# A change to a kernel

A Trainium2 kernel in raw Bass. Each change is traced through the code before it is run; then its result is given, and at the end why.

## The inputs

The reference program's inputs, by name, type and shape:

~~~text
x: float32 [8, 128, 256]
ctx_1024: float32 [8, 128, 128]
L0_xattn_Wq: float32 [256, 2048]
L0_xattn_Wk: float32 [128, 2048]
L0_xattn_Wv: float32 [128, 2048]
L0_xattn_Wo: float32 [2048, 256]
L0_xattn_gq: float32 [128]
L0_xattn_gk: float32 [128]
L0_ffn_gate_W_packed: int32 [2048, 128]
L0_ffn_gate_scales: float32 [2048, 8]
L0_ffn_up_W_packed: int32 [2048, 128]
L0_ffn_up_scales: float32 [2048, 8]
L0_ffn_down_W_packed: int32 [256, 1024]
L0_ffn_down_scales: float32 [256, 64]
~~~

## The kernel

This version passes the check below. Parts that the changes do not touch are left out, as marked.

~~~python
from contextlib import ExitStack
import concourse.bass as bass
from concourse import mybir
from concourse.alu_op_type import AluOpType as ALU
ACT = mybir.ActivationFunctionType
AX_X = mybir.AxisListType.X
F32 = mybir.dt.float32
F16 = mybir.dt.float16
BF16 = mybir.dt.bfloat16
I32 = mybir.dt.int32
U16 = mybir.dt.uint16
P = 128
B, T, DIM = 8, 128, 256
CD = 128
H, D = 16, 128
INNER = H * D
MLP = 2048
BLK = 32
KD = DIM // P
HG = 4
NG = H // HG
NS = B * NG
CH = MLP // (2 * P)
HT = 512
EPS = 1e-5
S_X = 2.0 ** 8
S_W = 2.0 ** 10
S_C = 2.0 ** 7
S_M = 2.0 ** 10
S_Q = 2.0 ** 6
S_K = 2.0 ** 8
S_P = 2.0 ** 10
S_U = 2.0 ** 7
S_F = 2.0 ** 5
S_I = 2.0 ** 3
S_QQ = 2.0 ** 3
FP4_BIAS = 2.0 ** 14
def part(view, n, shape):
    names = "abcd"[:len(shape)]
    sizes = dict(zip(names, shape))
    return view[:, 0:n].rearrange(f"p ({' '.join(names)}) -> p {' '.join(names)}", **sizes)
def need(eng, sem, value):
    if value > 0:
        eng.wait_ge(sem, value)
def xattn_ffn(nc, x, ctx, ctx_t, wq, wk, wv_t, wo, gq, gk, packed, scales, out):
    with ExitStack() as stack:
        def sb(name, shape, dt):
            return stack.enter_context(nc.sbuf_tensor(name, shape, dt))
        def sem(name):
            return stack.enter_context(nc.semaphore(name))
        bank = [stack.enter_context(nc.psum_tensor(f"bank{i}", [P, 512], F32)) for i in range(8)]
# ... lines 52 to 55 left out
        wq_lo = sb("wq_lo", [P, KD, INNER], F16)
        wk_hi = sb("wk_hi", [P, INNER], F16)
        wk_lo = sb("wk_lo", [P, INNER], F16)
        ct_hi = sb("ct_hi", [P, B * T], F16)
        ct_lo = sb("ct_lo", [P, B * T], F16)
        cx_hi = sb("cx_hi", [P, B * CD], F16)
        cx_lo = sb("cx_lo", [P, B * CD], F16)
        m_hi = sb("m_hi", [P, H, DIM], F16)
        m_lo = sb("m_lo", [P, H, DIM], F16)
        ident = sb("ident", [P, P], F32)
        ones = sb("ones", [P, 1], F16)
        ones_b = sb("ones_b", [P, 1], BF16)
        zeros = sb("zeros", [P, P], F16)
        mhalf = sb("mhalf", [P, B], F32)
        gains = sb("gains", [P, 3], F32)
        NF = CH * 3 * DIM
        stage = sb("stage", [P, 2 * NF], F32)
        wq_f = part(stage[:, 0:4096], 4096, (KD, INNER))
        wk_f = stage[:, 4096:6144]
        wv_f = stage[:, 6144:8192]
        wo_f = stage[:, 8192:12288]
        codes = stage[:, 0:NF].bitcast(I32)
        scale_f = stage[:, NF:2 * NF]
        ffn = sb("ffn", [P, 4 * NF], F16)
        wf_hi = ffn[:, 0:2 * NF]
        wf_lo = ffn[:, 2 * NF:4 * NF]
        xn1 = ffn[:, 0:4096].bitcast(F32)
        ct_f = ffn[:, 4096:6144].bitcast(F32)
        cx_f = ffn[:, 6144:8192].bitcast(F32)
        q_ring = sb("q_ring", [P, 2, 2, 512], F16)
        k_ring = sb("k_ring", [P, 2, 2, 512], F16)
        u_ring = sb("u_ring", [P, 2, 2, 512], F16)
        pt_ring = sb("pt_ring", [P, 2, 2, 512], F16)
        q_sq = sb("q_sq", [P, 512], F32)
        q_sq_lo = sb("q_sq_lo", [P, 512], F16)
        k_sq = sb("k_sq", [P, HG, T], F32)
        kn = sb("kn", [P, 2, 512], F32)
        prob = sb("prob", [P, 2, 512], F32)
        pn = sb("pn", [P, 2, 512], F32)
        kms = sb("kms", [P, 4, HG], F32)
        kss = sb("kss", [P, 4, HG], F32)
        k_rstd = sb("k_rstd", [P, 4, HG], F32)
        qms = sb("qms", [P, 4, HG], F32)
        q_rstd = sb("q_rstd", [P, 4, HG], F32)
        neg_top = sb("neg_top", [P, 4, HG], F32)
        den = sb("den", [P, 4, HG], F32)
        rden = sb("rden", [P, 4, HG], F32)
        stats = sb("stats", [P, B, 6], F32)
        mean_var = sb("mean_var", [P, B, 2], F32)
        var_eps = sb("var_eps", [P, B], F32)
        rstd = sb("rstd", [P, B], F32)
        ln2_raw = sb("ln2_raw", [P, 6], F32)
        ln2_small = sb("ln2_small", [P, 4], F32)
        xn2 = sb("xn2", [P, DIM], F32)
        CW = 3 * DIM
        code16 = sb("code16", [P, CW], U16)
        sign16 = sb("sign16", [P, CW], U16)
        sc_hi = sb("sc_hi", [P, CW], BF16)
        sc_lo = sb("sc_lo", [P, CW], F16)
        q_sq_hi = q_sq[:, :].bitcast(BF16).rearrange("p (n two) -> p n two", two=2)[:, :, 1]
        def code_chunk(c):
            return codes[:, c * CW:c * CW + CW].bitcast(U16)
        x_in = [sem(f"x_in{i}") for i in range(2)]
        W_NAMES = ("ct_a", "wk0", "wq0", "wk1", "wq1", "wk2", "wq2", "wk3", "wq3", "cx_a", "ct_b", "cx_b",
                   "wv", "wo0", "wo1")
        w_in = {n: sem(f"{n}_in") for n in W_NAMES}
        gains_in, codes_in, scales_in = sem("gains_in"), sem("codes_in"), sem("scales_in")
        out_done = sem("out_done")
        const_done, gain_done = sem("const_done"), sem("gain_done")
        dve_self = sem("dve_self")
        pool_self = sem("pool_self")
        w_hi = sem("w_hi")
        lo_done = {n: sem(f"{n}_lo_done") for n in W_NAMES[:-3]}
        ln_var, ln_rstd, ln_norm = sem("ln_var"), sem("ln_rstd"), sem("ln_norm")
        ln_turned, ln_hi, ln_lo = sem("ln_turned"), sem("ln_hi"), sem("ln_lo")
        m_prod, m_hi_done, m_lo_done = sem("m_prod"), sem("m_hi_done"), sem("m_lo_done")
        k_proj, k_turned, q_proj, q_sumsq = sem("k_proj"), sem("k_turned"), sem("q_proj"), sem("q_sumsq")
        scores, p_turned, mixed, out_proj = sem("scores"), sem("p_turned"), sem("mixed"), sem("out_proj")
        k_squared, kt_hi, q_squared = sem("k_squared"), sem("kt_hi"), sem("q_squared")
        exps, pt_hi = sem("exps"), sem("pt_hi")
        k_summed, k_meansq, k_normed, kt_lo = sem("k_summed"), sem("k_meansq"), sem("k_normed"), sem("kt_lo")
        q_meansq, q_lo, topped, neg_topped = sem("q_meansq"), sem("q_lo"), sem("topped"), sem("neg_topped")
        q_sq_split = sem("q_sq_split")
        rden_done, pt_lo, u_hi, u_lo = sem("rden_done"), sem("pt_lo"), sem("u_hi"), sem("u_lo")
        residual = sem("residual")
        k_rstd_done, q_rstd_done, p_normed = sem("k_rstd_done"), sem("q_rstd_done"), sem("p_normed")
        coded, signed, joined = sem("coded"), sem("signed"), sem("joined")
        sc_hi_done, sc_lo_done = sem("sc_hi_done"), sem("sc_lo_done")
        hi_decoded, decoded = sem("hi_decoded"), sem("decoded")
        ln2_stats, ln2_mean, ln2_var, ln2_rstd = (sem(f"ln2_{n}") for n in ("stats", "mean", "var", "rstd"))
        ln2_norm, ln2_turned, ln2_hi, ln2_lo = (sem(f"ln2_{n}") for n in ("norm", "turned", "hi", "lo"))
        gate_up, gelued, hidden, h_hi, h_lo = (sem(n) for n in ("gate_up", "gelued", "hidden", "h_hi", "h_lo"))
        down, summed, y_done = sem("down"), sem("summed"), sem("y_done")
        def head_piece(w, g):
            return w[..., 512 * g:512 * g + 512]
        splits = [("ct_a", ct_f[:, 0:2 * T], ct_hi[:, 0:2 * T], ct_lo[:, 0:2 * T], S_C)]
        for g in range(NG):
            splits.append((f"wk{g}", head_piece(wk_f, g), head_piece(wk_hi, g), head_piece(wk_lo, g), S_W))
            splits.append((f"wq{g}", head_piece(wq_f, g), head_piece(wq_hi, g), head_piece(wq_lo, g), S_W))
        splits += [("cx_a", cx_f[:, 0:2 * CD], cx_hi[:, 0:2 * CD], cx_lo[:, 0:2 * CD], S_C),
                   ("ct_b", ct_f[:, 2 * T:], ct_hi[:, 2 * T:], ct_lo[:, 2 * T:], S_C),
                   ("cx_b", cx_f[:, 2 * CD:], cx_hi[:, 2 * CD:], cx_lo[:, 2 * CD:], S_C)]
        order = {piece[0]: n for n, piece in enumerate(splits)}
        GPSIMD_LOWS = ("wq2", "wq3")
        MG = H // 2
        FIRST, LAST = -3, NS + 4
        def valid(t):
            return 0 <= t < NS
        def batch_end(t):
            return 0 <= t < NS - NG and t % NG == NG - 1
        def heads(view):
            return view.rearrange("p (h n) -> p h n", h=HG)
        S_BANK, T_BANK, U_BANK, K_BANK, Q_BANK, O_BANK, R_BANK = (bank[0], bank[1]), *bank[2:8]
        M_BANK = (O_BANK, U_BANK)
        def top(t):
            return R_BANK[:, 8 + HG * (t % 2):8 + HG * (t % 2) + HG]
        LN_PARTS = [(0, 2), (2, 4), (4, 6), (6, 8)]
        def turn_view(s):
            b = S_BANK[(s - 1) % 2] if s < NS else R_BANK
            return b[:, 0:256].rearrange("p (k t) -> p k t", k=KD)
        def ln_view(n):
            if n == 0:
                return U_BANK[:, :].rearrange("p (k t) -> p k t", k=KD), slice(0, 2 * T)
            return turn_view(n + 1), slice(T * (n + 1), T * (n + 2))
        def ln2_view(b):
            return turn_view(NG * b + 10)
        def ln_slot(s):
            return s - 1 if 2 <= s < B else None
        TILES = [(c0 + dc, half, i) for c0 in range(0, CH, 2) for half in range(2) for dc in range(2)
                 for i in range(2)]
        NU = len(TILES)
        GATE, UP = (4, 5), (0, 1)
        SUM = (2, 3, 7, 6)
        def sum_tile(half, t):
            return bank[SUM[2 * half + t // 2]][:, DIM * (t % 2):DIM * (t % 2) + DIM]
        def first_tile(half):
            return next(u for u, x in enumerate(TILES) if x[1] == half)
        def last_tile(half):
            return max(u for u, x in enumerate(TILES) if x[1] == half)
        def slot_part(s):
            for c, base in ((0, 8), (1, 19), (2, 30)):
                if base <= s < base + 6:
                    return c, s - base
            return None
        def slot_weights(s):
            for c, base in ((0, 11), (1, 23)):
                if base <= s < base + 12:
                    return c, (s - base) // 2, (s - base) % 2
            return None
        PART_TILE = {3: 2, 4: 8, 5: 11, 6: 16, 7: 19}
        def tile_parts(u):
            for c, base in PART_TILE.items():
                if base <= u < base + 3:
                    return [(c, 2 * (u - base)), (c, 2 * (u - base) + 1)]
            return []
        block = stack.enter_context(nc.Block())
        @block.sync
        def _(sp):
            x_v = x.rearrange("(b t) n -> t b n", t=T)
            wo_v = wo.rearrange("(h d) n -> d h n", d=D)
            wq_v = wq.rearrange("(k p) n -> p k n", p=P)
            def load(name, dst, src):
                sp.dma_start(dst, src).then_inc(w_in[name], 16)
            def load_wk(g):
                load(f"wk{g}", head_piece(wk_f, g), head_piece(wk, g))
            def load_wq(g):
                load(f"wq{g}", head_piece(wq_f, g), head_piece(wq_v, g))
            def load_wo(i):
                load(f"wo{i}", part(wo_f[:, 2048 * i:2048 * i + 2048], 2048, (8, DIM)),
                     wo_v[:, 8 * i:8 * i + 8, :])
            load("ct_a", ct_f[:, 0:2 * T], ctx_t[:, 0:2 * T])
            load_wk(0)
            load_wq(0)
            load_wk(1)
            load_wq(1)
            load_wk(2)
            load("wv", wv_f, wv_t)
            load_wo(0)
            load_wq(2)
            load_wk(3)
            load_wq(3)
            sp.dma_start(x_sb[:, 2:B, :], x_v[:, 2:B, :]).then_inc(x_in[1], 16)
            cx_v = ctx.rearrange("(b t) c -> t b c", t=T)
            load("cx_a", part(cx_f, 2 * CD, (2, CD)), cx_v[:, 0:2, :])
            load_wo(1)
            load("ct_b", ct_f[:, 2 * T:], ctx_t[:, 2 * T:])
            load("cx_b", part(cx_f[:, 2 * CD:], (B - 2) * CD, (B - 2, CD)), cx_v[:, 2:B, :])
            for g in range(NG):
                sp.wait_ge(lo_done[f"wk{g}"], 1)
                sp.wait_ge(lo_done[f"wq{g}"], 1)
            sp.dma_start(codes, packed).then_inc(codes_in, 16)
            sp.wait_ge(m_prod, MG)
            for i in range(8):
                sp.dma_start(scale_f[16 * i:16 * i + 16, :],
                             scales[i:i + 1, :].broadcast_to([16, NF])).then_inc(scales_in, 16)
            out_v = out.rearrange("(b t) n -> t b n", t=T)
            for b in range(B):
                sp.wait_ge(y_done, b + 1)
                sp.dma_start(out_v[:, b, :], x_sb[:, b, :]).then_inc(out_done, 16)
            sp.wait_ge(out_done, 16 * B)
        @block.gpsimd
        def _(pool):
            nc.gpsimd.memset(ident[:, :], 0.0).then_inc(pool_self, 1)
            nc.gpsimd.memset(mhalf[:, :], -0.5).then_inc(pool_self, 1)
            nc.gpsimd.memset(ones[:, :], 1.0).then_inc(pool_self, 1)
            nc.gpsimd.memset(ones_b[:, :], 1.0).then_inc(pool_self, 1)
            nc.gpsimd.memset(zeros[:, :], 0.0).then_inc(pool_self, 1)
            pool.wait_ge(pool_self, 5)
            nc.gpsimd.affine_select(out=ident[:, :], in_=ident[:, :], compare_op=ALU.not_equal, fill=1.0,
                                    base=0, pattern=[[-1, P]], channel_multiplier=1).then_inc(const_done, 1)
            def ln_root(n):
                pool.wait_ge(ln_var, n + 1)
                a, b = LN_PARTS[n]
                nc.gpsimd.tensor_tensor(rstd[:, a:b], var_eps[:, a:b], mhalf[:, a:b], ALU.pow).then_inc(ln_rstd, 1)
            def ln_norm_tile(t):
                pool.wait_ge(ln_rstd, t // 2 + 1)
                nc.gpsimd.tensor_scalar(xn1[:, DIM * t:DIM * t + DIM], x_sb[:, t, :], mean_var[:, t, 0:1],
                                        rstd[:, t:t + 1], ALU.subtract, ALU.mult).then_inc(ln_norm, 1)
            def low(piece):
                name, src, hi, lo, _ = splits[order[piece]]
                pool.wait_ge(w_hi, order[piece] + 1)
                nc.gpsimd.tensor_tensor(lo, src, hi, ALU.subtract).then_inc(lo_done[name], 1)
            def normalise_weights(t):
                pool.wait_ge(rden_done, t + 1)
                need(pool, p_turned, t - 1)
                nc.gpsimd.tensor_tensor(
                    heads(pn[:, t % 2, :]), heads(prob[:, t % 2, :]),
                    rden[:, t % 4, :].unsqueeze(2).broadcast_to([P, HG, T]), ALU.mult).then_inc(p_normed, 1)
            def square_low(t):
                pool.wait_ge(q_squared, t + 1)
                need(pool, q_sumsq, t)
                nc.gpsimd.tensor_tensor(q_sq_lo[:, :], q_sq[:, :], q_sq_hi, ALU.subtract).then_inc(q_sq_split, 1)
            def key_root(t):
                pool.wait_ge(k_meansq, t + 1)
                nc.gpsimd.tensor_tensor(k_rstd[:, t % 4, :], kms[:, t % 4, :], mhalf[:, 0:HG],
                                        ALU.pow).then_inc(k_rstd_done, 1)
            def query_root(t):
                pool.wait_ge(q_meansq, t + 1)
                nc.gpsimd.tensor_tensor(q_rstd[:, t % 4, :], qms[:, t % 4, :], mhalf[:, 0:HG],
                                        ALU.pow).then_inc(q_rstd_done, 1)
            def ln2_root(b):
                pool.wait_ge(ln2_var, b + 1)
                nc.gpsimd.tensor_tensor(ln2_small[:, 3:4], ln2_small[:, 2:3], mhalf[:, 0:1],
                                        ALU.pow).then_inc(ln2_rstd, 1)
            def ln2_norm_tile(b):
                pool.wait_ge(ln2_rstd, b + 1)
                need(pool, ln2_turned, b)
                nc.gpsimd.tensor_scalar(xn2[:, :], x_sb[:, b, :], ln2_small[:, 0:1], ln2_small[:, 3:4],
                                        ALU.subtract, ALU.mult).then_inc(ln2_norm, 1)
            def weights(c, n, a=0, b=DIM):
                w, sc = ((wf_hi, sc_hi), (wf_lo, sc_lo))[n // 3]
                if n == 0 and a == 0:
                    if c == 0:
                        pool.wait_ge(ln_turned, B - 1)
                    pool.wait_ge(joined, 2 * c + 2)
                    pool.wait_ge(sc_hi_done, c + 1)
                if n == 3 and a == 0:
                    pool.wait_ge(sc_lo_done, c + 1)
                k = slice(DIM * (n % 3) + a, DIM * (n % 3) + b)
                mags = code_chunk(c).bitcast(F16).rearrange("p (two n) -> p two n", two=2)
                dst = w[:, c * 2 * CW:c * 2 * CW + 2 * CW].rearrange("p (two n) -> p two n", two=2)
                ins = nc.gpsimd.tensor_tensor(dst[:, :, k], mags[:, :, k],
                                              sc[:, k].unsqueeze(1).broadcast_to([P, 2, b - a]), ALU.mult)
                if n == 2 and b == DIM:
                    ins.then_inc(hi_decoded, 1)
                if n == 5 and b == DIM:
                    ins.then_inc(decoded, 1)
            ln_root(0)
            for s in range(FIRST, LAST):
                if valid(s - 1):
# ... lines 326 to 354 left out
        def _(act):
# ... lines 356 to 358 left out
            def split(piece):
                name, src, hi, lo, scale = splits[order[piece]]
                act.wait_ge(w_in[name], 16)
                ins = nc.scalar.activation(hi, src, ACT.Copy, scale=scale)
                if name in GPSIMD_LOWS:
                    ins = nc.scalar.activation(src, src, ACT.Copy, scale=scale)
                ins.then_inc(w_hi, 1)
            def ln_high(n):
                act.wait_ge(ln_turned, n + 1)
                src, t = ln_view(n)
                nc.scalar.activation(xt_hi[:, :, t], src, ACT.Copy, scale=S_X).then_inc(ln_hi, 1)
            def m_high(i):
                act.wait_ge(m_prod, i + 1)
                nc.scalar.activation(m_hi[:, 2 * i:2 * i + 2, :],
                                     M_BANK[i % 2][:, :].rearrange("p (h n) -> p h n", h=2),
                                     ACT.Copy, scale=S_M).then_inc(m_hi_done, 1)
            def weights_high(t):
                act.wait_ge(p_turned, t + 1)
                need(act, mixed, t - 1)
                nc.scalar.activation(pt_ring[:, t % 2, 0, :], T_BANK[:, :], ACT.Copy, scale=S_P).then_inc(pt_hi, 1)
            def mix_high(t):
                act.wait_ge(mixed, t + 1)
                need(act, out_proj, t - 1)
                nc.scalar.activation(u_ring[:, t % 2, 0, :], U_BANK[:, :], ACT.Copy,
                                     scale=S_U / (S_C * S_P)).then_inc(u_hi, 1)
            def exponentials(t):
                act.wait_ge(neg_topped, t + 1)
                need(act, p_normed, t - 1)
                for i in range(HG):
                    h = slice(T * i, T * i + T)
                    ins = nc.scalar.activation(prob[:, t % 2, h], S_BANK[t % 2][:, h], ACT.Exp,
                                               scale=q_rstd[:, t % 4, i:i + 1], bias=neg_top[:, t % 4, i:i + 1],
                                               accum_out=den[:, t % 4, i:i + 1])
                ins.then_inc(exps, 1)
            def keys_high(t):
                act.wait_ge(k_turned, t + 1)
                need(act, scores, t - 1)
                nc.scalar.activation(k_ring[:, t % 2, 0, :], T_BANK[:, :], ACT.Copy, scale=S_K).then_inc(kt_hi, 1)
            def square_keys(t):
                act.wait_ge(k_proj, t + 1)
                need(act, k_summed, t)
                nc.scalar.activation(k_sq[:, :, :].rearrange("p h d -> p (h d)"), K_BANK[:, :],
                                     ACT.Square, scale=1.0 / (S_W * S_C)).then_inc(k_squared, 1)
            def queries_high(t):
                act.wait_ge(q_proj, t + 1)
                need(act, scores, t - 1)
                nc.scalar.activation(q_ring[:, t % 2, 0, :], Q_BANK[:, :], ACT.Copy,
                                     scale=gains[:, 2:3])
            def square_queries(t):
                act.wait_ge(q_proj, t + 1)
                need(act, q_sumsq, t)
                nc.scalar.activation(q_sq[:, :], Q_BANK[:, :], ACT.Square,
                                     scale=S_QQ / (S_W * S_X)).then_inc(q_squared, 1)
            def ln2_high(b):
                act.wait_ge(ln2_turned, b + 1)
                nc.scalar.activation(xt_hi[:, :, T * b:T * b + T], ln2_view(b), ACT.Copy,
                                     scale=S_X).then_inc(ln2_hi, 1)
            def scales_high(c):
                if c == 0:
                    act.wait_ge(scales_in, 16 * 8)
                need(act, hi_decoded, c)
                need(act, sc_lo_done, c)
                nc.scalar.activation(sc_hi[:, :], scale_f[:, c * CW:c * CW + CW], ACT.Copy,
                                     scale=S_F * FP4_BIAS).then_inc(sc_hi_done, 1)
            def gelu(u):
                act.wait_ge(gate_up, u + 1)
                if u < 2:
                    act.wait_ge(p_normed, NS - 1 + u)
                else:
                    act.wait_ge(hidden, u - 1)
                nc.scalar.activation(prob[:, u % 2, :], bank[GATE[u % 2]][:, :], ACT.Gelu_apprx_tanh,
                                     scale=1.0 / (S_F * S_X)).then_inc(gelued, 1)
            def hidden_high(u):
                act.wait_ge(hidden, u + 1)
                if u < 2:
                    act.wait_ge(mixed, NS - 1 + u)
                else:
                    act.wait_ge(down, u - 1)
                nc.scalar.activation(pt_ring[:, u % 2, 0, :], bank[UP[u % 2]][:, :], ACT.Copy).then_inc(h_hi, 1)
            for piece in ("ct_a", "wk0", "wq0", "wk1"):
                split(piece)
# ... lines 440 to 496 left out
        def _(dve):
            link_n = [0]
            def link(ins):
                link_n[0] += 1
                ins.then_inc(dve_self, 1)
                dve.wait_ge(dve_self, link_n[0])
            def ln_stats(n):
                a, b = LN_PARTS[n]
                dve.wait_ge(x_in[min(n, 1)], 16)
                for i in range(a, b):
                    ins = nc.vector.bn_stats(stats[:, i, :], x_sb[:, i, :])
                link(ins)
                for i in range(a, b):
                    ins = nc.vector.bn_aggr(mean_var[:, i, :], stats[:, i, :])
                link(ins)
                nc.vector.tensor_scalar(var_eps[:, a:b], mean_var[:, a:b, 1], EPS, None, ALU.add).then_inc(ln_var, 1)
            def ln_norm_tile(t):
                dve.wait_ge(ln_rstd, 1)
                nc.vector.tensor_scalar(xn1[:, DIM * t:DIM * t + DIM], x_sb[:, t, :], mean_var[:, t, 0:1],
                                        rstd[:, t:t + 1], ALU.subtract, ALU.mult).then_inc(ln_norm, 1)
            def ln_low(n):
                dve.wait_ge(ln_hi, n + 1)
                src, t = ln_view(n)
                nc.vector.scalar_tensor_tensor(out=xt_lo[:, :, t], in0=src, scalar=S_X, in1=xt_hi[:, :, t],
                                               op0=ALU.mult, op1=ALU.subtract).then_inc(ln_lo, 1)
            def split(piece):
                name, src, hi, lo, scale = splits[order[piece]]
                dve.wait_ge(w_hi, order[piece] + 1)
                nc.vector.scalar_tensor_tensor(out=lo, in0=src, scalar=scale, in1=hi, op0=ALU.mult,
                                               op1=ALU.subtract).then_inc(lo_done[name], 1)
            def m_low(i):
                dve.wait_ge(m_hi_done, i + 1)
                nc.vector.scalar_tensor_tensor(
                    out=m_lo[:, 2 * i:2 * i + 2, :], in0=M_BANK[i % 2][:, :].rearrange("p (h n) -> p h n", h=2),
                    scalar=S_M, in1=m_hi[:, 2 * i:2 * i + 2, :], op0=ALU.mult,
                    op1=ALU.subtract).then_inc(m_lo_done, 1)
            q_c2 = (float(D) ** -0.5 / (S_Q * S_K)) ** 2
            k_c2 = (1.0 / (S_W * S_C)) ** 2
            def normalise_keys(t):
                dve.wait_ge(k_rstd_done, t + 1)
                need(dve, k_turned, t - 1)
                nc.vector.tensor_tensor(heads(kn[:, t % 2, :]), heads(K_BANK[:, :]),
                                        k_rstd[:, t % 4, :].unsqueeze(2).broadcast_to([P, HG, D]),
                                        ALU.mult).then_inc(k_normed, 1)
            def row_tops(t):
                dve.wait_ge(scores, t + 1)
                dve.wait_ge(q_sumsq, t + 1)
                nc.vector.reduce_max(top(t), heads(S_BANK[t % 2][:, :]), AX_X).then_inc(topped, 1)
            def negate_tops(t):
                dve.wait_ge(topped, t + 1)
                dve.wait_ge(q_rstd_done, t + 1)
                nc.vector.scalar_tensor_tensor(out=neg_top[:, t % 4, :], in0=top(t), scalar=-1.0,
                                               in1=q_rstd[:, t % 4, :], op0=ALU.mult,
                                               op1=ALU.mult).then_inc(neg_topped, 1)
            def row_sums(t):
                dve.wait_ge(exps, t + 1)
                nc.vector.reciprocal(rden[:, t % 4, :], den[:, t % 4, :]).then_inc(rden_done, 1)
            def weights_low(t):
                dve.wait_ge(pt_hi, t + 1)
                nc.vector.scalar_tensor_tensor(out=pt_ring[:, t % 2, 1, :], in0=T_BANK[:, :], scalar=S_P,
                                               in1=pt_ring[:, t % 2, 0, :], op0=ALU.mult,
                                               op1=ALU.subtract).then_inc(pt_lo, 1)
            def queries_low(t):
                dve.wait_ge(q_squared, t + 1)
                nc.vector.scalar_tensor_tensor(out=q_ring[:, t % 2, 1, :], in0=Q_BANK[:, :], scalar=gains[:, 2:3],
                                               in1=q_ring[:, t % 2, 0, :], op0=ALU.mult,
                                               op1=ALU.subtract).then_inc(q_lo, 1)
            def sum_keys(t):
                dve.wait_ge(k_squared, t + 1)
                nc.vector.reduce_sum(kss[:, t % 4, :], k_sq[:, :, :], AX_X).then_inc(k_summed, 1)
            def key_means(t):
                dve.wait_ge(k_summed, t + 1)
                nc.vector.tensor_scalar(kms[:, t % 4, :], kss[:, t % 4, :], 1.0 / (D * k_c2), EPS / k_c2,
                                        ALU.mult, ALU.add).then_inc(k_meansq, 1)
            def keys_low(t):
                dve.wait_ge(kt_hi, t + 1)
                nc.vector.scalar_tensor_tensor(out=k_ring[:, t % 2, 1, :], in0=T_BANK[:, :], scalar=S_K,
                                               in1=k_ring[:, t % 2, 0, :], op0=ALU.mult,
                                               op1=ALU.subtract).then_inc(kt_lo, 1)
            def mix_low(t):
                dve.wait_ge(u_hi, t + 1)
                nc.vector.scalar_tensor_tensor(out=u_ring[:, t % 2, 1, :], in0=U_BANK[:, :],
                                               scalar=S_U / (S_C * S_P), in1=u_ring[:, t % 2, 0, :],
                                               op0=ALU.mult, op1=ALU.subtract).then_inc(u_lo, 1)
            def query_means(t):
                dve.wait_ge(q_sumsq, t + 1)
                nc.vector.tensor_scalar(qms[:, t % 4, :], R_BANK[:, 0:HG], 1.0 / (D * q_c2 * S_QQ * S_QQ),
                                        EPS / q_c2, ALU.mult, ALU.add).then_inc(q_meansq, 1)
            def add_attention(b):
                dve.wait_ge(out_proj, NG * b + NG)
                nc.vector.scalar_tensor_tensor(out=x_sb[:, b, :], in0=O_BANK[:, 0:DIM], scalar=1.0 / (S_M * S_U),
                                               in1=x_sb[:, b, :], op0=ALU.mult, op1=ALU.add).then_inc(residual, 1)
            def ln2_moments(b):
                dve.wait_ge(residual, b + 1)
                nc.vector.bn_stats(ln2_raw[:, :], x_sb[:, b, :]).then_inc(ln2_stats, 1)
            def ln2_variance(b):
                dve.wait_ge(ln2_stats, b + 1)
                need(dve, ln2_norm, b)
                nc.vector.bn_aggr(ln2_small[:, 0:2], ln2_raw[:, :]).then_inc(ln2_mean, 1)
                dve.wait_ge(ln2_mean, b + 1)
                nc.vector.tensor_scalar(ln2_small[:, 2:3], ln2_small[:, 1:2], EPS, None,
                                        ALU.add).then_inc(ln2_var, 1)
            def ln2_low(b):
                dve.wait_ge(ln2_hi, b + 1)
                cols = slice(T * b, T * b + T)
                nc.vector.scalar_tensor_tensor(out=xt_lo[:, :, cols], in0=ln2_view(b), scalar=S_X,
                                               in1=xt_hi[:, :, cols], op0=ALU.mult,
                                               op1=ALU.subtract).then_inc(ln2_lo, 1)
            def signs(c, n):
                need(dve, joined, 2 * c + n)
                mask, up = ((0x08, 12), (0x80, 8))[n]
                nc.vector.tensor_scalar(sign16[:, :], code16[:, :], mask, up, ALU.bitwise_and,
                                        ALU.logical_shift_left)
            def magnitude(c, n):
                mask, up = ((0x07, 9), (0x70, 5))[n]
                nc.vector.tensor_scalar(code_chunk(c)[:, CW * n:CW * n + CW], code16[:, :], mask, up,
                                        ALU.bitwise_and, ALU.logical_shift_left).then_inc(signed, 1)
            def join(c, n):
                dve.wait_ge(signed, 2 * c + n + 1)
                dst = code_chunk(c)[:, CW * n:CW * n + CW]
                nc.vector.tensor_tensor(dst, dst, sign16[:, :], ALU.bitwise_or).then_inc(joined, 1)
            def decode(c, n):
# ... lines 619 to 629 left out
                else:
                    dve.wait_ge(sc_hi_done, c + 1)
                    need(dve, decoded, c)
                    nc.vector.scalar_tensor_tensor(out=sc_lo[:, :], in0=scale_f[:, c * CW:c * CW + CW],
                                                   scalar=S_F * FP4_BIAS, in1=sc_hi[:, :], op0=ALU.mult,
                                                   op1=ALU.subtract).then_inc(sc_lo_done, 1)
            def hide(u):
                dve.wait_ge(gelued, u + 1)
                up = bank[UP[u % 2]]
                nc.vector.scalar_tensor_tensor(out=up[:, :], in0=up[:, :], scalar=S_I / (S_F * S_X),
                                               in1=prob[:, u % 2, :], op0=ALU.mult,
                                               op1=ALU.mult).then_inc(hidden, 1)
            def hidden_low(u):
                dve.wait_ge(h_hi, u + 1)
                nc.vector.tensor_tensor(pt_ring[:, u % 2, 1, :], bank[UP[u % 2]][:, :], pt_ring[:, u % 2, 0, :],
                                        ALU.subtract).then_inc(h_lo, 1)
            def finish(half):
                for t in range(4):
                    dve.wait_ge(summed, 2 * half + t // 2 + 1)
                    b = 4 * half + t
                    nc.vector.scalar_tensor_tensor(out=x_sb[:, b, :], in0=sum_tile(half, t),
                                                   scalar=1.0 / (S_F * S_I), in1=x_sb[:, b, :],
                                                   op0=ALU.mult, op1=ALU.add).then_inc(y_done, 1)
            ln_stats(0)
            split("ct_a")
            ln_norm_tile(0)
            ln_norm_tile(1)
            split("wk0")
            split("wq0")
            dve.wait_ge(gains_in, 32)
            nc.vector.scalar_tensor_tensor(out=gains[:, 2:3], in0=gains[:, 0:1], scalar=S_Q / (S_W * S_X),
                                           in1=gains[:, 1:2], op0=ALU.mult, op1=ALU.mult).then_inc(gain_done, 1)
            for s in range(FIRST, LAST):
                if batch_end(s - 5):
                    add_attention((s - 5) // NG)
                if valid(s + 2):
                    normalise_keys(s + 2)
                if valid(s - 2):
                    weights_low(s - 2)
                if valid(s):
                    row_tops(s)
                if valid(s + 1):
                    queries_low(s + 1)
                if valid(s):
                    negate_tops(s)
                if valid(s + 3):
                    sum_keys(s + 3)
                if batch_end(s - 6):
                    ln2_variance((s - 6) // NG)
                if valid(s + 3):
                    key_means(s + 3)
                if ln_slot(s):
                    ln_low(ln_slot(s))
                if batch_end(s - 7):
                    ln2_low((s - 7) // NG)
                if valid(s + 2):
                    keys_low(s + 2)
                part_s = slot_part(s)
                if part_s:
                    decode(*part_s)
                if valid(s - 3):
                    mix_low(s - 3)
                if batch_end(s - 5):
                    ln2_moments((s - 5) // NG)
                if valid(s):
                    row_sums(s)
                if valid(s + 1):
                    query_means(s + 1)
                if s == -3:
                    ln_low(0)
                    split("wk1")
                if s == -2:
                    split("wq1")
                    m_low(0)
                    m_low(1)
                    split("wk2")
                    ln_stats(1)
                if s == -1:
                    split("wk3")
                    m_low(2)
                    m_low(3)
                if s == 0:
                    m_low(4)
                    m_low(5)
                    split("cx_a")
                if s == 1:
                    m_low(6)
                    m_low(7)
                if s in (2, 4):
                    ln_stats(s // 2 + 1)
                if s == 3:
                    split("ct_b")
                if s == 5:
                    split("cx_b")
                if s == NS + 1:
                    hide(0)
                    hidden_low(0)
                if s == NS + 2:
                    hide(1)
                    hidden_low(1)
            add_attention(B - 1)
# ... lines 731 to 746 left out
        def _(pe):
            def three(dst, a, b, first=True, last=True):
                (a_hi, a_lo), (b_hi, b_lo) = a, b
                nc.tensor.matmul(dst, a_hi, b_hi, start=first, stop=False)
                nc.tensor.matmul(dst, a_hi, b_lo, start=False, stop=False)
                return nc.tensor.matmul(dst, a_lo, b_hi, start=False, stop=last)
            def ln_turn(n):
                dst, t = ln_view(n)
                tiles = range(t.start // T, t.stop // T)
                pe.wait_ge(ln_norm, tiles[-1] + 1)
                if n:
                    pe.wait_ge(exps, n + 1)
                for k in range(KD):
                    for j, b in enumerate(tiles):
                        ins = nc.tensor.transpose(dst[:, k, T * j:T * j + T],
                                                  xn1[:, DIM * b + P * k:DIM * b + P * k + P], ident[:, :])
                ins.then_inc(ln_turned, 1)
            def m_product(i):
                if i >= 2:
                    pe.wait_ge(m_lo_done, i - 1)
                pe.wait_ge(w_in["wv"], 16)
                pe.wait_ge(w_in["wo0" if i < 4 else "wo1"], 16)
                for t in range(2):
                    h = 2 * i + t
                    ins = nc.tensor.matmul(M_BANK[i % 2][:, DIM * t:DIM * t + DIM],
                                           wv_f[:, CD * h:CD * h + CD], wo_f[:, DIM * h:DIM * h + DIM],
                                           start=True, stop=True)
                ins.then_inc(m_prod, 1)
            def ln2_turn(b):
                pe.wait_ge(ln2_norm, b + 1)
                need(pe, ln2_lo, b)
                if b < B - 2:
                    pe.wait_ge(exps, NG * b + 10)
                else:
                    pe.wait_ge(neg_topped, NS)
                for k in range(KD):
                    ins = nc.tensor.transpose(ln2_view(b)[:, k, :],
                                              xn2[:, :].rearrange("p (f two) -> p two f", two=2)[:, k, :],
                                              ident[:, :])
                ins.then_inc(ln2_turned, 1)
            def turn_weights(t):
                pe.wait_ge(p_normed, t + 1)
                if valid(t + 3):
                    pe.wait_ge(kt_lo, t + 4)
                else:
                    pe.wait_ge(kt_lo, NS)
                    pe.wait_ge(pt_lo, t)
                for i in range(HG):
                    h = slice(T * i, T * i + T)
                    ins = nc.tensor.transpose(T_BANK[:, h], pn[:, t % 2, h], ident[:, :])
                ins.then_inc(p_turned, 1)
            def turn_keys(t):
                pe.wait_ge(k_normed, t + 1)
                need(pe, kt_lo, t)
                need(pe, pt_lo, t - 3)
                for i in range(HG):
                    h = slice(T * i, T * i + T)
                    ins = nc.tensor.transpose(T_BANK[:, h], kn[:, t % 2, h], ident[:, :])
                ins.then_inc(k_turned, 1)
            def score(t):
                pe.wait_ge(q_lo, t + 1)
                pe.wait_ge(kt_lo, t + 1)
                need(pe, exps, t - 1)
                if ln_slot(t - 1):
                    pe.wait_ge(ln_lo, ln_slot(t - 1) + 1)
                if batch_end(t - 8):
                    pe.wait_ge(ln2_lo, (t - 8) // NG + 1)
                r = t % 2
                for i in range(HG):
                    h = slice(T * i, T * i + T)
                    ins = three(S_BANK[r][:, h], (q_ring[:, r, 0, h], q_ring[:, r, 1, h]),
                                (k_ring[:, r, 0, h], k_ring[:, r, 1, h]))
                ins.then_inc(scores, 1)
            def mix(t):
                pe.wait_ge(pt_lo, t + 1)
                need(pe, u_lo, t)
                if t == 0:
                    pe.wait_ge(lo_done["cx_a"], 1)
                    pe.wait_ge(m_lo_done, MG)
                if t == 2 * NG:
                    pe.wait_ge(lo_done["cx_b"], 1)
                c = slice(CD * (t // NG), CD * (t // NG) + CD)
                three(U_BANK[:, :], (cx_hi[:, c], cx_lo[:, c]),
                      (pt_ring[:, t % 2, 0, :], pt_ring[:, t % 2, 1, :])).then_inc(mixed, 1)
            def project_keys(t):
                need(pe, k_normed, t)
                need(pe, k_squared, t)
                b, g = t // NG, t % NG
                if t < NG:
                    pe.wait_ge(lo_done[f"wk{g}"], 1)
                if t in (0, 2 * NG):
                    pe.wait_ge(lo_done["ct_b" if t else "ct_a"], 1)
                c, w = slice(T * b, T * b + T), slice(512 * g, 512 * g + 512)
                three(K_BANK[:, :], (ct_hi[:, c], ct_lo[:, c]), (wk_hi[:, w], wk_lo[:, w])).then_inc(k_proj, 1)
            def project_out(t):
                pe.wait_ge(u_lo, t + 1)
# ... lines 843 to 845 left out
                if g == 0:
                    need(pe, residual, b)
                for i in range(HG):
                    h = slice(T * i, T * i + T)
                    ins = three(O_BANK[:, 0:DIM], (u_ring[:, t % 2, 0, h], u_ring[:, t % 2, 1, h]),
                                (m_hi[:, HG * g + i, :], m_lo[:, HG * g + i, :]),
                                g == 0 and i == 0, g == NG - 1 and i == HG - 1)
                ins.then_inc(out_proj, 1)
            def project_queries(t):
# ... lines 855 to 861 left out
                c = slice(T * b, T * b + T)
                for i in range(HG):
                    w = slice(D * (HG * g + i), D * (HG * g + i) + D)
                    for k in range(KD):
                        ins = three(Q_BANK[:, T * i:T * i + T], (wq_hi[:, k, w], wq_lo[:, k, w]),
                                    (xt_hi[:, k, c], xt_lo[:, k, c]), k == 0, k == KD - 1)
                ins.then_inc(q_proj, 1)
            def sum_queries(t):
                pe.wait_ge(q_sq_split, t + 1)
                need(pe, q_meansq, t)
                need(pe, neg_topped, t)
                for i in range(HG):
                    h = slice(T * i, T * i + T)
                    nc.tensor.matmul(R_BANK[:, i:i + 1], q_sq_hi[:, h], ones_b[:, :], start=True, stop=False)
                    ins = nc.tensor.matmul(R_BANK[:, i:i + 1], q_sq_lo[:, h], ones[:, :], start=False, stop=True)
                ins.then_inc(q_sumsq, 1)
            def gates_and_ups(u):
                c, half, i = TILES[u]
                if u == 0:
                    pe.wait_ge(ln2_lo, B // 2)
                    pe.wait_ge(k_normed, NS)
                    pe.wait_ge(exps, NS - 1)
                elif u == 1:
                    pe.wait_ge(q_lo, NS)
                    pe.wait_ge(q_squared, NS)
                    pe.wait_ge(exps, NS)
                else:
                    pe.wait_ge(gelued, u - 1)
# ... lines 890 to 964 left out
def kernel(**inputs):
# ... lines 966 to 969 left out
    def columns(w):
        return w.T.reshape(w.shape[1], CH, P, 2).transpose(0, 1, 3, 2).reshape(w.shape[1], CH, 2 * P)
# ... lines 972 to 991 left out
    args = [nc.dram_tensor(n, v.shape, mybir.dt.from_np(v.dtype), kind="ExternalInput").ap()
            for n, v in arrays.items()]
    out = nc.dram_tensor("out", (B * T, DIM), F32, kind="ExternalOutput").ap()
# ... lines 995 to 998 left out
~~~

## The check

Each version is built for the chip and then run in the instruction-level simulator with its race detector on. The run must end, and the outputs must be finite and agree with the reference within bounds. A version can fail by a data race, a semaphore race, a deadlock, NaN or inf, wrong values, a read of memory that it has not written, or a refusal by the build. The simulator fills memory that was never written with NaN and refuses most reads of bytes that still belong to an earlier tile.

## Change 1, to the kernel above

~~~diff
--- before.py
+++ after.py
@@ -88,7 +88,7 @@
         pt_ring = sb("pt_ring", [P, 2, 2, 512], F16)
         q_sq = sb("q_sq", [P, 512], F32)
         q_sq_lo = sb("q_sq_lo", [P, 512], F16)
-        k_sq = sb("k_sq", [P, HG, T], F32)
+        k_sq = sb("k_sq", [P, HG, T + 1], F32)
         kn = sb("kn", [P, 2, 512], F32)
         prob = sb("prob", [P, 2, 512], F32)
         pn = sb("pn", [P, 2, 512], F32)
@@ -124,6 +124,7 @@
         const_done, gain_done = sem("const_done"), sem("gain_done")
         dve_self = sem("dve_self")
         pool_self = sem("pool_self")
+        eps_set = sem("eps_set")
         w_hi = sem("w_hi")
         lo_done = {n: sem(f"{n}_lo_done") for n in W_NAMES[:-3]}
         ln_var, ln_rstd, ln_norm = sem("ln_var"), sem("ln_rstd"), sem("ln_norm")
@@ -258,6 +259,7 @@
             nc.gpsimd.memset(ident[:, :], 0.0).then_inc(pool_self, 1)
             nc.gpsimd.memset(mhalf[:, :], -0.5).then_inc(pool_self, 1)
             nc.gpsimd.memset(ones[:, :], 1.0).then_inc(pool_self, 1)
+            nc.gpsimd.memset(k_sq[:, :, T:T + 1], EPS).then_inc(eps_set, 1)
             nc.gpsimd.memset(ones_b[:, :], 1.0).then_inc(pool_self, 1)
             nc.gpsimd.memset(zeros[:, :], 0.0).then_inc(pool_self, 1)
             pool.wait_ge(pool_self, 5)
@@ -276,18 +278,18 @@
                 pool.wait_ge(w_hi, order[piece] + 1)
                 nc.gpsimd.tensor_tensor(lo, src, hi, ALU.subtract).then_inc(lo_done[name], 1)
             def normalise_weights(t):
-                pool.wait_ge(rden_done, t + 1)
+                pool.wait_ge(exps, t + 1)
                 need(pool, p_turned, t - 1)
                 nc.gpsimd.tensor_tensor(
                     heads(pn[:, t % 2, :]), heads(prob[:, t % 2, :]),
-                    rden[:, t % 4, :].unsqueeze(2).broadcast_to([P, HG, T]), ALU.mult).then_inc(p_normed, 1)
+                    den[:, t % 4, :].unsqueeze(2).broadcast_to([P, HG, T]), ALU.mult).then_inc(p_normed, 1)
             def square_low(t):
                 pool.wait_ge(q_squared, t + 1)
                 need(pool, q_sumsq, t)
                 nc.gpsimd.tensor_tensor(q_sq_lo[:, :], q_sq[:, :], q_sq_hi, ALU.subtract).then_inc(q_sq_split, 1)
             def key_root(t):
-                pool.wait_ge(k_meansq, t + 1)
-                nc.gpsimd.tensor_tensor(k_rstd[:, t % 4, :], kms[:, t % 4, :], mhalf[:, 0:HG],
+                pool.wait_ge(k_summed, t + 1)
+                nc.gpsimd.tensor_tensor(k_rstd[:, t % 4, :], kss[:, t % 4, :], mhalf[:, 0:HG],
                                         ALU.pow).then_inc(k_rstd_done, 1)
             def query_root(t):
                 pool.wait_ge(q_meansq, t + 1)
@@ -393,12 +395,13 @@
             def keys_high(t):
                 act.wait_ge(k_turned, t + 1)
                 need(act, scores, t - 1)
-                nc.scalar.activation(k_ring[:, t % 2, 0, :], T_BANK[:, :], ACT.Copy, scale=S_K).then_inc(kt_hi, 1)
+                nc.scalar.activation(k_ring[:, t % 2, 0, :], T_BANK[:, :], ACT.Copy,
+                                     scale=S_K / (S_W * S_C)).then_inc(kt_hi, 1)
             def square_keys(t):
                 act.wait_ge(k_proj, t + 1)
                 need(act, k_summed, t)
-                nc.scalar.activation(k_sq[:, :, :].rearrange("p h d -> p (h d)"), K_BANK[:, :],
-                                     ACT.Square, scale=1.0 / (S_W * S_C)).then_inc(k_squared, 1)
+                nc.scalar.activation(k_sq[:, :, 0:T], heads(K_BANK[:, :]),
+                                     ACT.Square, scale=float(D) ** -0.5 / (S_W * S_C)).then_inc(k_squared, 1)
             def queries_high(t):
                 act.wait_ge(q_proj, t + 1)
                 need(act, scores, t - 1)
@@ -531,7 +534,6 @@
                     scalar=S_M, in1=m_hi[:, 2 * i:2 * i + 2, :], op0=ALU.mult,
                     op1=ALU.subtract).then_inc(m_lo_done, 1)
             q_c2 = (float(D) ** -0.5 / (S_Q * S_K)) ** 2
-            k_c2 = (1.0 / (S_W * S_C)) ** 2
             def normalise_keys(t):
                 dve.wait_ge(k_rstd_done, t + 1)
                 need(dve, k_turned, t - 1)
@@ -548,9 +550,6 @@
                 nc.vector.scalar_tensor_tensor(out=neg_top[:, t % 4, :], in0=top(t), scalar=-1.0,
                                                in1=q_rstd[:, t % 4, :], op0=ALU.mult,
                                                op1=ALU.mult).then_inc(neg_topped, 1)
-            def row_sums(t):
-                dve.wait_ge(exps, t + 1)
-                nc.vector.reciprocal(rden[:, t % 4, :], den[:, t % 4, :]).then_inc(rden_done, 1)
             def weights_low(t):
                 dve.wait_ge(pt_hi, t + 1)
                 nc.vector.scalar_tensor_tensor(out=pt_ring[:, t % 2, 1, :], in0=T_BANK[:, :], scalar=S_P,
@@ -563,14 +562,13 @@
                                                op1=ALU.subtract).then_inc(q_lo, 1)
             def sum_keys(t):
                 dve.wait_ge(k_squared, t + 1)
+                if t == 0:
+                    dve.wait_ge(eps_set, 1)
                 nc.vector.reduce_sum(kss[:, t % 4, :], k_sq[:, :, :], AX_X).then_inc(k_summed, 1)
-            def key_means(t):
-                dve.wait_ge(k_summed, t + 1)
-                nc.vector.tensor_scalar(kms[:, t % 4, :], kss[:, t % 4, :], 1.0 / (D * k_c2), EPS / k_c2,
-                                        ALU.mult, ALU.add).then_inc(k_meansq, 1)
             def keys_low(t):
                 dve.wait_ge(kt_hi, t + 1)
-                nc.vector.scalar_tensor_tensor(out=k_ring[:, t % 2, 1, :], in0=T_BANK[:, :], scalar=S_K,
+                nc.vector.scalar_tensor_tensor(out=k_ring[:, t % 2, 1, :], in0=T_BANK[:, :],
+                                               scalar=S_K / (S_W * S_C),
                                                in1=k_ring[:, t % 2, 0, :], op0=ALU.mult,
                                                op1=ALU.subtract).then_inc(kt_lo, 1)
             def mix_low(t):
@@ -676,8 +674,6 @@
                     sum_keys(s + 3)
                 if batch_end(s - 6):
                     ln2_variance((s - 6) // NG)
-                if valid(s + 3):
-                    key_means(s + 3)
                 if ln_slot(s):
                     ln_low(ln_slot(s))
                 if batch_end(s - 7):
@@ -691,8 +687,6 @@
                     mix_low(s - 3)
                 if batch_end(s - 5):
                     ln2_moments((s - 5) // NG)
-                if valid(s):
-                    row_sums(s)
                 if valid(s + 1):
                     query_means(s + 1)
                 if s == -3:
~~~

### Trace

1. Diff, in order.
 - `k_sq` grows to `[P, HG, T + 1]`, 2048 to 2064 bytes per partition.
 - New semaphore `eps_set`, and a Pool memset of `k_sq[:, :, T:T + 1]` to EPS.
 - `normalise_weights`: its wait moves from `rden_done` to `exps`, its second operand from `rden` to `den`; the op stays `ALU.mult`.
 - `key_root`: its wait moves to `k_summed`, its source to `kss`.
 - `keys_high`, `keys_low`: scale becomes `S_K / (S_W * S_C)`.
 - `square_keys`: output `k_sq[:, :, 0:T]`, scale `float(D) ** -0.5 / (S_W * S_C)`.
 - `k_c2`, `row_sums`, `key_means` and both calls go; `sum_keys(0)` gains a wait on `eps_set`.

2. Space and operands. The growth is 16 bytes. `heads(K_BANK[:, :])` is `[P, 4, 128]`, matching `k_sq[:, :, 0:T]`, since T = D = 128. ScalarE may read PSUM, and the fp32 output goes to SBUF. Pool touches only SBUF in its memset, in `kss` and in `den`.

3. Does `sum_keys` read an unwritten column? `reduce_sum(kss[:, t % 4, :], k_sq[:, :, :], AX_X)` now takes 129 elements per head. Columns 0 to 127 come from `square_keys(t)` through `k_squared >= t + 1`. Column 128 is written once by Pool. DVE waits `eps_set >= 1` at t = 0, before the first reduce, and its later reduces are issued after that wait. ScalarE never writes column 128 again, so the constant survives every trip.

4. Does the added memset upset `pool_self`? It increments `eps_set`, so five memsets still increment `pool_self`, and `pool.wait_ge(pool_self, 5)` still means those five. `eps_set` has one increment and one wait value.

5. Key arithmetic. Before, `kms = kss/(D*k_c2) + EPS/k_c2`, whose power of -0.5 is the true reciprocal root divided by `S_W * S_C`. `K_BANK` carries `S_W * S_C`, so `kn` was the normalised key. Now the squared scale makes the sum mean(k²), and column 128 adds EPS; `k_rstd` is the true reciprocal root and `kn` is larger by 2^17. `keys_high` and `keys_low` both divide by 2^17. The scaled high piece has the old magnitude, and the low piece subtracts the same scaled value. The key side is algebraically unchanged.

6. `kss` is now read by another engine. Can `sum_keys(4)` overwrite slot 0 before `key_root(0)` reads it? At s = 1 DVE runs `normalise_keys(3)`, waiting `k_rstd_done >= 4`, before `sum_keys(4)`. Four roots are complete, including `key_root(0)`. At the last trip, t = 31, `sum_keys(31)` follows `normalise_keys(30)`, which requires 31 roots; slot 3 was last read by root 27. Closed. The read after write is `pool.wait_ge(k_summed, t + 1)`.

7. Waits removed with `key_means` and `row_sums`: DVE on `k_summed`, DVE on `exps`. Their products `kms`, `k_meansq`, `rden`, `rden_done` have no remaining printed reader or waiter. Does another ring lean on DVE's wait for `exps`? `neg_top` slot t%4 is rewritten by `negate_tops(t + 4)`, behind `row_tops(t + 4)`, which waits `scores >= t + 5`; `score(t + 4)` waits `exps >= t + 3`, so exponentials(t) is finished. `q_rstd` slot t%4 is rewritten by `query_root(t + 4)`, after `query_means(t + 4)`, which DVE issues at s = t + 3 after `row_tops(t + 3)`; that implies `exps >= t + 2`. Both orders remain.

8. `den` on Pool. `exponentials(t)` writes four columns and puts `exps` on the last ACTIVATE; the Trainium skill gives ScalarE a strict FIFO queue. Pool waits `exps >= t + 1`. Reuse of slot t%4 by exponentials(t + 4) needs `p_normed >= t + 3`, past normalise_weights(t). No early overwrite, and no cycle: `exps(t)` needs only `p_normed >= t - 1`.

9. What does the new multiplication compute? `accum_out=den[...]` is the sum of the exponentials along each head's 128 keys; the Trainium skill says the accumulator output adds the results along the free dimension. It is a sum and not its inverse. The old path formed `reciprocal(rden, den)` and multiplied by it. The new line is `den[:, t % 4, :]...broadcast_to([P, HG, T]), ALU.mult`, so `pn = e * den` where it was `e / den`. Each row is too large by den².

10. Is that undone later? `weights_high` keeps `scale=S_P`, `mix_high` keeps `S_U / (S_C * S_P)`, and `add_attention` keeps `1.0 / (S_M * S_U)`. None divides by a per-row sum, and den varies by row and head, so no constant could. In t = 0, t = 15 and t = 31 alike, the row sum of `pn` is den² where it should be 1. The residual `x_sb` receives this error through `add_attention`, and the output starts from that `x_sb` in `finish`.

11. Does it overflow first? `pt_ring` is F16 and holds 1024 * e * den; with e at most 1, it stays under 65504 while den is under about 64. For scores of about unit spread over 128 keys, the top is near 2.5 and den is near 17, giving about 17000. `u_ring` holds 128 times the mix; with a weight norm around 40 and contexts of unit size that is near 5500 typically. Flat rows, with den in the thirties, reach a spread of about 17000, still several spreads below the limit. Inputs are not printed, so inf is possible but less likely than large finite values. The second norm then rescales the rows and keeps the later layers finite.

12. Hidden parts, among others: `downs` is left out, and `decode`, `gates_and_ups`, `kernel`, `project_out` and `project_queries` are partly left out; the finding does not rest on them.

13. Weighing. The key rewrite, its constant column and the moved waits close. The softmax multiplied by its own sum is wrong on every schedule, in all 32 slots. The forecast is finite wrong values, with overflow to inf or NaN in the F16 rings as the runner-up.

Verdict before the run: it gives wrong values (chance of passing: 3 in 100).

### Result

The version produced NaN or inf.

~~~text
NonfiniteError: u_ring has 7027 nonfinite elements, 10.72235107421875%
~~~

## Trying a fix

Step 9 found this fault; step 11 named its overflow. The 7027 elements are 10.722% of 65536, one `[P, 512]` F16 piece of `u_ring`, the ring filled from the oversized mix. The repair must make the Pool instruction divide by `den`, keeping `row_sums` and `rden_done` out.

~~~diff
--- before.py
+++ after.py
@@ -283,5 +283,5 @@
                 nc.gpsimd.tensor_tensor(
                     heads(pn[:, t % 2, :]), heads(prob[:, t % 2, :]),
-                    den[:, t % 4, :].unsqueeze(2).broadcast_to([P, HG, T]), ALU.mult).then_inc(p_normed, 1)
+                    den[:, t % 4, :].unsqueeze(2).broadcast_to([P, HG, T]), ALU.divide).then_inc(p_normed, 1)
             def square_low(t):
                 pool.wait_ge(q_squared, t + 1)
~~~

Each row of `pn` again sums to one, so the existing scales in `weights_high` and `mix_high` fit F16. The subtracted row top keeps `den` near one or above, so no division by zero arises. Operands, waits and space stay as they are, and the key path closes. The remaining risk is that the build or simulator refuses a divide on Pool, or that an unprinted line holds another fault; a pass is likely. Chance of passing: 90 in 100.

The patched version was refused by the build.

~~~text
AssertionError: tensor_tensor on nc.gpsimd: divide with in0 dt.float32, in1 dt.float32 and out dt.float32 has no Pool-engine datapath: with a floating-point out the Pool engine runs only pow, or add, subtract and mult on floating-point inputs (neuron-cc: NCC_IBIR766 "the Pool engine only supports pow/add/subtract/mult for float TensorTensor", or NCC_IXCG966 / NCC_IXCG083 when in0 is a 32- or 64-bit integer); use nc.vector.tensor_tensor
  line 989, in kernel: xattn_ffn(nc, *args, out)
  line 257, in xattn_ffn: @block.gpsimd
  line 328, in _: normalise_weights(s - 1)
  line 283, in normalise_weights: nc.gpsimd.tensor_tensor(
~~~

### A second try, on top of the first

The first cause was right, but its patch fell short. `normalise_weights` issues `nc.gpsimd.tensor_tensor` with fp32 inputs and output, and the message allows Pool only pow, add, subtract and mult there, so divide is refused at build and nothing ran. The inverse of `den` must come from an allowed operation. Pool already takes reciprocal roots with `ALU.pow`; an exponent of minus one gives the inverse, and `ALU.mult` can then apply it. Both must stay in this Pool function, because its call stands in a left-out line and `row_sums` is to stay out. The product reads what the power wrote, so a wait on `rden_done` goes between. The exponent takes over the bytes of `kms`, which no printed line uses any more, and gets its own semaphore.

~~~diff
--- before.py
+++ after.py
@@ -93,5 +93,5 @@
         prob = sb("prob", [P, 2, 512], F32)
         pn = sb("pn", [P, 2, 512], F32)
-        kms = sb("kms", [P, 4, HG], F32)
+        minus_one = sb("minus_one", [P, HG], F32)
         kss = sb("kss", [P, 4, HG], F32)
         k_rstd = sb("k_rstd", [P, 4, HG], F32)
@@ -126,4 +126,5 @@
         pool_self = sem("pool_self")
         eps_set = sem("eps_set")
+        minus_one_set = sem("minus_one_set")
         w_hi = sem("w_hi")
         lo_done = {n: sem(f"{n}_lo_done") for n in W_NAMES[:-3]}
@@ -261,4 +262,5 @@
             nc.gpsimd.memset(ones[:, :], 1.0).then_inc(pool_self, 1)
             nc.gpsimd.memset(k_sq[:, :, T:T + 1], EPS).then_inc(eps_set, 1)
+            nc.gpsimd.memset(minus_one[:, :], -1.0).then_inc(minus_one_set, 1)
             nc.gpsimd.memset(ones_b[:, :], 1.0).then_inc(pool_self, 1)
             nc.gpsimd.memset(zeros[:, :], 0.0).then_inc(pool_self, 1)
@@ -281,7 +283,12 @@
                 pool.wait_ge(exps, t + 1)
                 need(pool, p_turned, t - 1)
+                if t == 0:
+                    pool.wait_ge(minus_one_set, 1)
+                nc.gpsimd.tensor_tensor(rden[:, t % 4, :], den[:, t % 4, :], minus_one[:, :],
+                                        ALU.pow).then_inc(rden_done, 1)
+                pool.wait_ge(rden_done, t + 1)
                 nc.gpsimd.tensor_tensor(
                     heads(pn[:, t % 2, :]), heads(prob[:, t % 2, :]),
-                    den[:, t % 4, :].unsqueeze(2).broadcast_to([P, HG, T]), ALU.divide).then_inc(p_normed, 1)
+                    rden[:, t % 4, :].unsqueeze(2).broadcast_to([P, HG, T]), ALU.mult).then_inc(p_normed, 1)
             def square_low(t):
                 pool.wait_ge(q_squared, t + 1)
~~~

Pow and mult are both allowed, and their product is the exponential over its row sum. `rden_done` counts one power per tile, so t + 1 names the right one. Reuse of an `rden` slot follows `p_turned >= t - 1`, which implies the product of four tiles earlier finished. `pool_self` keeps its count of five, and space shrinks. The risks are a left-out line that names `kms`, and a fault that the NaN hid; both look small. Chance of passing: 88 in 100.

The patched version passed the check.

The pass confirms that dividing by the row sum ends the overflow; the patched version was not run on a chip. It cures the fault and keeps `row_sums` and `key_means` out, but gives Pool a second instruction and a wait per tile. "Both must stay in this Pool function" is too strong: the inverse could also come from `reciprocal` on VectorE, with Pool waiting for it, at the price of bringing back the work of `row_sums`. No run tested the new wait or the exponent's semaphore alone.

## Why change 1 failed

Softmax divides each exponential by its row's sum; the rule comes from the code. The Trainium skill on activation tables supports that the accumulator output adds results along the free dimension, so `den` must be inverted before it is a factor. Before the change, `row_sums` formed that inverse and Pool waited for `rden_done`. A chip would be harmed too, since the same instructions leave each row of `pn` too large by a factor of den²; the chip was not run.

The trace in hindsight. Steps 9 and 10 reached the cause; step 11 chose the wrong symptom, and step 13 carried it into the verdict, with overflow in the F16 rings only as the runner-up. Step 11 assumed scores of about unit spread, den "near 17" or "in the thirties", and contexts of unit size, though the inputs are unprinted, and concluded "still several spreads below the limit". At its own spread of 17000 the limit of 65504 is only about 3.9 spreads from zero, and the spread grows faster than den.

The printed code allows den up to 128, since the top exponential is about 1 and a head has 128 keys. `pt_ring` alone could reach 1024·128 = 131072, and `u_ring` 128·den²·mean, with mean the weighted mean of the context. Taking den near 60, with a norm of the row's exponentials of about 5.6 and contexts of unit size, the spread is about 43000, so a limit 1.5 spreads away is passed by a noticeable share of elements. Such a bound would have ranked overflow to NaN or inf first, or level with finite wrong values.

The key rewrite in step 5 recounts correctly: 2^10·2^7 = 2^17. The slot counts of steps 6 to 8 also stand, and the patched version passed with the key rewrite in place.

To carry over. When a change drops a normalisation that feeds F16 buffers, bound each F16 write by the largest row sum the code allows (here 128 keys) before choosing finite wrong values over overflow; an estimate from assumed inputs does not settle it.
